# A change to a kernel

A Trainium2 kernel in raw Bass. Each change is traced through the code before it is run; then its result is given, and at the end why.

## The inputs

From the reference program:

~~~python
kernel_name = 'mk_flamingo_gated_d1_seqx_r4_7e94e8'
~~~

The reference program's inputs, by name, type and shape:

~~~text
x: float32 [4, 512, 512]
ctx_1024: float32 [4, 512, 256]
g_xattn: float32 [1]
g_ffn: float32 [1]
L0_xattn_Wq: float32 [128, 256]
L0_xattn_bq: float32 [128]
L0_xattn_Wk: float32 [128, 256]
L0_xattn_bk: float32 [128]
L0_ffn_gate_w: float32 [1408, 512]
L0_ffn_up_w: float32 [1408, 512]
L0_ffn_down_w: float32 [512, 1408]
L0_ffn_gate_s: float32 [1408]
L0_ffn_up_s: float32 [1408]
L0_ffn_down_s: float32 [512]
~~~

## The kernel

This version passes the check below.

~~~python
import concourse.bass as bass
from concourse import mybir
from concourse.alu_op_type import AluOpType as ALU
from contextlib import ExitStack
P = 128
B, S, C, D, F = 4, 512, 256, 128, 1408
T = S // P
CT = C // P
NU = F // P
NP = 3 * T
EPS = 1e-5
HI, LO = 0, 1
Q, K = 0, 1
GATE, UP, DOWN = 0, 1, 2
W3 = 3
WARM_UP = 18
DMA = 16
EVENTS = [("unit", 1), ("unit", 2), ("unit", 3), ("unit", 4), ("unit", 5), ("turn", (0, 1)),
          ("unit", 6), ("turn", (2,)), ("unit", 7), ("turn", (3,)), ("unit", 8), ("unit", 9), ("unit", 10),
          ("unit", NU)]
LAST_EVENTS = [e for e in EVENTS if e[0] == "unit" and e[1] < NU]
NE = len(EVENTS)
NTURN = sum(e[0] == "turn" for e in EVENTS)
STATS_AFTER, NORM_AFTER = 2, 4
def flamingo_kernel(nc, x, xT, ctxT, wqk, bqk, gates, w3, scales, down_s, out):
    f32, f32r, i32 = mybir.dt.float32, mybir.dt.float32r, mybir.dt.int32
    ACT = mybir.ActivationFunctionType
    AX = mybir.AxisListType
    ds = bass.ds
    x_rows = x.rearrange("b (t p) n -> b p t n", p=P)
    out_rows = out.rearrange("b (t p) n -> b p t n", p=P)
    xT_rows = xT.rearrange("b (k p) l -> b p k l", p=P)
    ctxT_rows = ctxT.rearrange("b (c p) s -> b p c s", p=P)
    with ExitStack() as stack:
        def sb(name, shape, dt=f32):
            return stack.enter_context(nc.sbuf_tensor(name, shape, dt))
        def sem(name):
            return stack.enter_context(nc.semaphore(name))
        X = sb("X", [P, B * T, S])
        Whi = sb("Whi", [P, W3, T * F], f32r)
        wraw = sb("wraw", [P, W3, F])
        actT = sb("actT", [P, 2, 2, T, S], f32r)
        mixT = sb("mixT", [P, 2, T, S], f32r)
        work = sb("work", [P, T, S])
        xraw = sb("xraw", [P, T, S])
        craw = sb("craw", [P, CT, S])
        csp = sb("csp", [P, 2, CT, S], f32r)
        qks = sb("qks", [P, 2, 2, S], f32r)
        wqs = sb("wqs", [P, 2, 2, CT, D], f32r)
        dsb = sb("dsb", [P, S])
        ident = sb("ident", [P, P])
        ones = sb("ones", [P, 1])
        half = sb("half", [P, T])
        zero = sb("zero", [P, 1])
        start = sb("start", [P, 2])
        epst = sb("epst", [P, T])
        bias = sb("bias", [P, 2])
        g2 = sb("g2", [P, 2])
        tg = sb("tg", [P, 2])
        usc = sb("usc", [P, 2, NU])
        st = sb("st", [P, T, 6])
        mv = sb("mv", [P, T, 2])
        ve = sb("ve", [P, T])
        rs = sb("rs", [P, T])
        ms = sb("ms", [P, T])
        s1 = sb("s1", [P, B * T])
        nb = sb("nb", [P, B * T])
        nmax = sb("nmax", [P, T])
        rsum = sb("rsum", [P, T])
        rinv = sb("rinv", [P, T])
        odd = sb("odd", [P, NP])
        oddp = sb("oddp", [P, 1])
        flag = sb("flag", [1, 1], i32)
        wqraw = work[:, 0, :]
        hid = work[:, 2:4, :]
        scaled = [work[:, 0, :], work[:, 1, :], wraw[:, 0, F - S:F], wraw[:, 1, F - S:F]]
        Whi_flat = Whi[:, :, :].rearrange("p m f -> p (m f)")
        wlo_gu = csp[:, :, :, :].rearrange("p a c s -> p (a c s)")
        wlo_dn = qks[:, :, :, :].rearrange("p a c s -> p (a c s)")
        actf = actT[:, :, :, :, :].rearrange("p e a k s -> p (e a k s)")
        Xf = X[:, :, :].rearrange("p t n -> p (t n)")
        def fl(ap):
            return ap.bitcast(f32)
        sc = stack.enter_context(nc.psum_tensor("sc", [P, T, S], f32))
        slot = stack.enter_context(nc.psum_tensor("slot", [P, 2, 2, S], f32))
        ctx_in, wqk_in, small_in, xt_in, x_in, const_in = (sem(n) for n in (
            "ctx_in", "wqk_in", "small_in", "xt_in", "x_in", "const_in"))
        w_in = [sem(f"w_in{n}") for n in range(W3)]
        ident_set, ident_ready = sem("ident_set"), sem("ident_ready")
        wqk_hi, wqk_lo, ctx_hi, ctx_lo = sem("wqk_hi"), sem("wqk_lo"), sem("ctx_hi"), sem("ctx_lo")
        proj_done, qk_hi, qk_lo = sem("proj_done"), sem("qk_hi"), sem("qk_lo")
        score_done, max_ready, exp_done, inv_ready, attn_ready = (sem(n) for n in (
            "score_done", "max_ready", "exp_done", "inv_ready", "attn_ready"))
        turned, turned_hi, turned_lo = sem("turned"), sem("turned_hi"), sem("turned_lo")
        xt_hi, xt_lo = sem("xt_hi"), sem("xt_lo")
        stats_raw, stats_ready, pool_step, scale_ready, tanh_ready = (sem(n) for n in (
            "stats_raw", "stats_ready", "pool_step", "scale_ready", "tanh_ready"))
        xt_scaled, const_set = sem("xt_scaled"), sem("const_set")
        shifted, mix_done, mix_free = sem("shifted"), sem("mix_done"), sem("mix_free")
        w_hi, w_checked, odd_summed, odd_total, flag_ready, dsb_ready = (sem(n) for n in (
            "w_hi", "w_checked", "odd_summed", "odd_total", "flag_ready", "dsb_ready"))
        stats2_raw, stats2_ready, rstd2_ready, normed = (sem(n) for n in (
            "stats2_raw", "stats2_ready", "rstd2_ready", "normed"))
        slot_ready, slot_free, silu_done, hid_hi, hid_lo, down_done = (sem(n) for n in (
            "slot_ready", "slot_free", "silu_done", "hid_hi", "hid_lo", "down_done"))
        out_free, bank_done, y_ready, y_last, y_out = (sem(n) for n in ("out_free", "bank_done", "y_ready", "y_last", "y_out"))
        raw_in, wlo_gu_ready, wlo_dn_ready = sem("raw_in"), sem("wlo_gu_ready"), sem("wlo_dn_ready")
        block = stack.enter_context(nc.Block())
        def by_weights(eng, program):
            eng.wait_ge(flag_ready, 1)
            some = eng.value_load(flag[0:1, 0:1], min_val=0, max_val=1)
            with eng.If(some > 0):
                program(True)
            with eng.Else():
                program(False)
        def events(b, last):
            for j, (kind, what) in enumerate(LAST_EVENTS if last else EVENTS):
                yield kind, what, b * NE + 1 + j, (1 + j) % 2
        @block.sync
        def _(sp):
            def load_piece(j, n):
                sp.dma_start(wraw[:, n, :], w3[ds(W3 * j + n, 1)].rearrange("o p f -> (o p) f")).then_inc(w_in[n], DMA)
            sp.dma_start(wqraw.rearrange("p (m c d) -> p m c d", m=2, c=CT),
                         wqk.rearrange("m (c p) d -> p m c d", p=P)).then_inc(wqk_in, DMA)
            sp.dma_start(craw[:, :, :], ctxT_rows[0]).then_inc(ctx_in, DMA)
            sp.dma_start(bias[:, :], bqk).then_inc(small_in, DMA)
            sp.dma_start(g2[:, :], gates.partition_broadcast(P)).then_inc(small_in, DMA)
            def load_context(b):
                sp.wait_ge(ctx_lo, b)
                sp.dma_start(craw[:, :, :], ctxT_rows[ds(b, 1)].rearrange("o p c s -> (o p) c s")).then_inc(ctx_in, DMA)
            def load_x(b):
                sp.wait_ge(x_in, b * DMA)
                sp.dma_start(Xf[:, ds(b * (T * S), T * S)].rearrange("p (t n) -> p t n", n=S),
                             x_rows[ds(b, 1)].rearrange("o p t n -> (o p) t n")).then_inc(x_in, DMA)
            def loads(b, more):
                if more:
                    load_context(b + 2)
                sp.wait_ge(xt_lo, (b + 1) * T)
                sp.dma_start(xraw[:, :, :], xT_rows[ds(b + 1, 1)].rearrange("o p k l -> (o p) k l")).then_inc(xt_in, DMA)
                for n in range(W3):
                    sp.wait_ge(w_checked, b * W3 + n + 1)
                    load_piece(b + 1, n)
                    if n == 0 and more:
                        load_x(b + 2)
            sp.dma_start(xraw[:, :, :], xT_rows[0]).then_inc(xt_in, DMA)
            load_context(1)
            sp.dma_start(X[:, 0:T, :], x_rows[0]).then_inc(x_in, DMA)
            load_piece(0, 0)
            sp.dma_start(usc[:, :, :].rearrange("p a u -> p (a u)"), scales).then_inc(const_in, DMA)
            sp.dma_start(dsb[:, :], down_s.partition_broadcast(P)).then_inc(const_in, DMA)
            load_piece(0, 1)
            load_piece(0, 2)
            load_x(1)
            with sp.Fori(0, B - 2) as b:
                loads(b, True)
            loads(B - 2, False)
            def phase_b(general):
                def raw_weights(b, i):
                    u, c = b * NU + i, (i % NU) * P
                    if not isinstance(b, int) or u > 0:
                        sp.wait_ge(wlo_dn_ready, u)
                    for m in (GATE, UP):
                        sp.dma_start(wraw[:, m, 0:T * P].rearrange("p (k c) -> p k c", c=P),
                                     w3[m * T:(m + 1) * T, :, c:c + P].rearrange("k p c -> p k c")).then_inc(raw_in, DMA)
                    for q in range(T):
                        at = (i % NU) * S + q * P
                        sp.dma_start(wraw[:, DOWN, q * P:(q + 1) * P],
                                     w3[DOWN * T + at // F, :, at % F:at % F + P]).then_inc(raw_in, DMA)
                def batch(b, last):
                    if general:
                        for kind, i, _, _ in events(b, last):
                            if kind == "unit":
                                raw_weights(b, i)
                    if not last:
                        sp.wait_ge(y_ready, (b + 1) * T)
                        sp.dma_start(out_rows[ds(b, 1)].rearrange("o p t n -> (o p) t n"),
                                     Xf[:, ds(b * (T * S), T * S)].rearrange("p (t n) -> p t n", n=S)).then_inc(y_out, DMA)
                    else:
                        for t, done, count in ((0, y_ready, b * T + 1), (1, y_last, 1), (2, y_ready, b * T + 2), (3, y_last, 2)):
                            sp.wait_ge(done, count)
                            sp.dma_start(out_rows[b][:, t, :], X[:, b * T + t, :]).then_inc(y_out, DMA)
                if general:
                    raw_weights(0, 0)
                with sp.Fori(0, B - 1) as b:
                    batch(b, False)
                batch(B - 1, True)
                sp.wait_ge(y_out, (B - 1 + T) * DMA)
            by_weights(sp, phase_b)
        @block.tensor
        def _(pe):
            MM = nc.tensor.matmul
            def project(b):
                pe.wait_ge(ctx_hi, b + 1)
                for m in (Q, K):
                    steps = [(wp, cp, c) for wp, cp in ((HI, HI), (LO, HI), (HI, LO)) for c in range(CT)]
                    for n, (wp, cp, c) in enumerate(steps):
                        if m == Q and n == 2 * CT:
                            pe.wait_ge(ctx_lo, b + 1)
                        last = MM(slot[:, 0, m, :], wqs[:, wp, m, c, :], csp[:, cp, c, :],
                                  start=(n == 0), stop=(n == len(steps) - 1))
                    last.then_inc(proj_done, 1)
            def scores(b):
                pe.wait_ge(qk_lo, 2 * b + 2)
                for t in range(T):
                    for n, (qp, kp) in enumerate(((HI, HI), (LO, HI), (HI, LO))):
                        last = MM(sc[:, t, :], qks[:, qp, Q, t * P:(t + 1) * P], qks[:, kp, K, :],
                                  start=(n == 0), stop=(n == 2))
                    last.then_inc(score_done, 1)
            def turn(bank, src, k):
                for t in range(T):
                    last = nc.tensor.transpose(bank[:, t * P:(t + 1) * P], src[:, t, k * P:(k + 1) * P], ident[:, :])
                return last
            def turn_attention(b):
                pe.wait_ge(attn_ready, (b + 1) * T)
                for k in range(T):
                    last = turn(sc[:, k, :], work, k)
                    if k % 2:
                        last.then_inc(turned, 1)
            def mix(b, t):
                pe.wait_ge(mix_free, b * T + t + 1)
                pe.wait_ge(xt_lo, b * T + t + 1)
                steps = ([(k, xp, HI) for k in range(T) for xp in (HI, LO)] + [(k, HI, LO) for k in range(T)])
                for n, (k, xp, ap) in enumerate(steps):
                    if t == 0 and k % 2 == 0 and xp == HI:
                        pe.wait_ge((turned_hi, turned_lo)[ap], 2 * b + k // 2 + 1)
                    last = MM(slot[:, 1, t % 2, :], actT[:, 0, xp, k, t * P:(t + 1) * P], mixT[:, ap, k, :],
                              start=(n == 0), stop=(n == len(steps) - 1))
                last.then_inc(mix_done, 1)
            pe.wait_ge(ident_ready, 2)
            for n in range(WARM_UP):
                MM(sc[:, 0, 0:P], ident[:, :], ident[:, :], start=True, stop=True)
            pe.wait_ge(wqk_lo, 1)
            project(0)
            scores(0)
            with pe.Fori(0, B - 1) as b:
                turn_attention(b)
                project(b + 1)
                mix(b, 0)
                scores(b + 1)
                for t in range(1, T):
                    mix(b, t)
            turn_attention(B - 1)
            mix(B - 1, 0)
            mix(B - 1, 1)
            pe.wait_ge(normed, T)
            for k in range(T):
                last = turn(sc[:, k, :], xraw, k)
                if k % 2:
                    last.then_inc(turned, 1)
            mix(B - 1, 2)
            mix(B - 1, 3)
            pe.wait_ge(odd_summed, 1)
            MM(slot[0:1, 0, 0, 0:1], oddp[:, 0:1], ones[:, 0:1], start=True, stop=True).then_inc(odd_total, 1)
            def phase_b(general):
                parts = ((HI, HI), (HI, LO), (LO, HI))[:3 if general else 2]
                def gate_up(b, i, s):
                    c, buf = (i % NU) * P, (b + 1 + i // NU) % 2
                    if general:
                        pe.wait_ge(wlo_gu_ready, b * NU + i + 1)
                    for m in (GATE, UP):
                        steps = [(k, wp, ap) for k in range(T) for wp, ap in parts]
                        for n, (k, wp, ap) in enumerate(steps):
                            w = Whi[:, m, k * F + c:k * F + c + P] if wp == HI else wlo_gu[:, (m * T + k) * P:(m * T + k + 1) * P]
                            last = MM(slot[:, s, m, :], w, actf[:, ds(buf * (2 * T * S) + (ap * T + k) * S, S)],
                                      start=(n == 0), stop=(n == len(steps) - 1))
                    last.then_inc(slot_ready, 1)
                def down(b, i, high_first):
                    by_tile = [(t, n) for t in range(T) for n in range(len(parts))]
                    pe.wait_ge(hid_hi if high_first else hid_lo, b * NU + i + 1)
                    if general:
                        pe.wait_ge(wlo_dn_ready, b * NU + i + 1)
                    for step, (t, n) in enumerate(sorted(by_tile, key=lambda tn: tn[1] > 0) if high_first else by_tile):
                        if i == 0 and n == 0:
                            pe.wait_ge(out_free, b * T + t + 1)
                        if high_first and step == T:
                            pe.wait_ge(hid_lo, b * NU + i + 1)
                        wp, hp = parts[n]
                        w = Whi[:, DOWN, i * S:(i + 1) * S] if wp == HI else wlo_dn[:, 0:S]
                        last = MM(sc[:, t, :], mixT[:, hp, i % T, t * P:(t + 1) * P], w,
                                  start=(i == 0 and n == 0), stop=(i == NU - 1 and n == len(parts) - 1))
                        if i == NU - 1 and n == len(parts) - 1:
                            last.then_inc(bank_done, 1)
                    if i < NU - 1:
                        last.then_inc(down_done, 1)
                def batch(b, last):
                    late = last and not general
                    for kind, what, e, s in events(b, last):
                        pe.wait_ge(slot_free, e + 1)
                        if kind == "unit":
                            gate_up(b, what, s)
                            if not (late and what == NU - 2):
                                for i in range(what - (2 if late and what == NU - 1 else 1), what):
                                    down(b, i, False)
                        else:
                            for n, k in enumerate(what):
                                if k == 0:
                                    pe.wait_ge(normed, (b + 2) * T)
                                turned_now = turn(slot[:, s, n, :], xraw, k)
                            turned_now.then_inc(slot_ready, 1)
                    if last:
                        down(b, NU - 1, True)
                pe.wait_ge(out_free, T)
                gate_up(0, 0, 0)
                pe.wait_ge(mix_free, B * T + 2)
                with pe.Fori(0, B - 1) as b:
                    batch(b, False)
                batch(B - 1, True)
            by_weights(pe, phase_b)
        @block.scalar
        def _(act):
            A = nc.scalar.activation
            def context_hi(b):
                act.wait_ge(ctx_in, (b + 1) * DMA)
                if not isinstance(b, int) or b > 0:
                    act.wait_ge(proj_done, 2 * b)
                A(csp[:, HI, :, :], craw[:, :, :], ACT.Copy).then_inc(ctx_hi, 1)
            def project_hi(b, which):
                for m in which:
                    act.wait_ge(proj_done, 2 * b + m + 1)
                    A(qks[:, HI, m, :], slot[:, 0, m, :], ACT.Identity, bias=bias[:, m:m + 1]).then_inc(qk_hi, 1)
            def exp(b):
                for t in range(T):
                    act.wait_ge(max_ready, b * T + t + 1)
                    A(work[:, t, :], sc[:, t, :], ACT.Exp, bias=nmax[:, t:t + 1],
                      accum_out=rsum[:, t:t + 1]).then_inc(exp_done, 1)
            def softmax(b):
                exp(b)
                for t in range(T):
                    act.wait_ge(inv_ready, 2 * b + t // 2 + 1)
                    A(work[:, t, :], work[:, t, :], ACT.Copy, scale=rinv[:, t:t + 1]).then_inc(attn_ready, 1)
            def turned_hi_half(b, h, dst):
                act.wait_ge(turned, 2 * b + h + 1)
                A(dst[:, 2 * h:2 * h + 2, :], sc[:, 2 * h:2 * h + 2, :], ACT.Copy).then_inc(turned_hi, 1)
            def shift(b, tiles):
                act.wait_ge(scale_ready, b + 1)
                for t in tiles:
                    row = Xf[:, ds(b * (T * S) + t * S, S)]
                    A(row, row, ACT.Identity, bias=nb[:, ds(b * T + t, 1)]).then_inc(shifted, 1)
            def weights_hi(j, n):
                act.wait_ge(w_in[n], (j + 1) * DMA)
                A(Whi_flat[:, ds((j * W3 + n) * F, F)], wraw[:, n, :], ACT.Copy).then_inc(w_hi, 1)
            act.wait_ge(wqk_in, DMA)
            A(wqs[:, HI, :, :, :].rearrange("p m c d -> p (m c d)"), wqraw, ACT.Copy).then_inc(wqk_hi, 1)
            context_hi(0)
            act.wait_ge(small_in, 2 * DMA)
            A(tg[:, :], g2[:, :], ACT.Tanh).then_inc(tanh_ready, 1)
            project_hi(0, (Q, K))
            context_hi(1)
            exp(0)
            weights_hi(0, 0)
            def attend(b, more, more2):
                for h in range(2):
                    turned_hi_half(b, h, mixT[:, HI])
                shift(b, (0,))
                if more:
                    project_hi(b + 1, (Q,))
                shift(b, (1,))
                if more:
                    project_hi(b + 1, (K,))
                if more2:
                    context_hi(b + 2)
                weights_hi(b, 1)
                shift(b, (2, 3))
                if more:
                    softmax(b + 1)
                weights_hi(b, 2)
                if more:
                    weights_hi(b + 1, 0)
            with act.Fori(0, B - 2) as b:
                attend(b, True, True)
            attend(B - 2, True, False)
            attend(B - 1, False, False)
            for h in range(2):
                turned_hi_half(B, h, actT[:, 1, HI])
            def phase_b(general):
                def unit(b, i, e, s):
                    act.wait_ge(slot_ready, e + 1)
                    A(craw[:, s, :], slot[:, s, GATE, :], ACT.Silu, scale=usc[:, GATE, i % NU:i % NU + 1]).then_inc(silu_done, 1)
                    act.wait_ge(slot_free, e + 3)
                    A(mixT[:, HI, (i % NU) % T, :], hid[:, s, :], ACT.Copy).then_inc(hid_hi, 1)
                def batch(b, last):
                    for kind, what, e, s in events(b, last):
                        if kind == "unit":
                            unit(b, what, e, s)
                        else:
                            act.wait_ge(slot_ready, e + 1)
                            A(actf[:, ds((b % 2) * (2 * T * S) + (HI * T + what[0]) * S, len(what) * S)],
                              slot[:, s, 0:len(what), :].rearrange("p k s -> p (k s)"), ACT.Copy).then_inc(turned_hi, 1)
                unit(0, 0, 0, 0)
                with act.Fori(0, B - 1) as b:
                    batch(b, False)
                batch(B - 1, True)
            by_weights(act, phase_b)
        @block.vector
        def _(dve):
            V = nc.vector
            def project_lo(b):
                for m in (Q, K):
                    dve.wait_ge(qk_hi, 2 * b + m + 1)
                    V.scalar_tensor_tensor(out=qks[:, LO, m, :], in0=slot[:, 0, m, :], scalar=bias[:, m:m + 1],
                                           in1=fl(qks[:, HI, m, :]), op0=ALU.add, op1=ALU.subtract).then_inc(qk_lo, 1)
            def row_stats(b, tiles, raw):
                for t in tiles:
                    V.bn_stats(st[:, t, :], Xf[:, ds(b * (T * S) + t * S, S)]).then_inc(raw, 1)
            def mean_variance(ready):
                for t in range(T):
                    last = V.bn_aggr(mv[:, t, :], st[:, t, :])
                last.then_inc(ready, 1)
            def softmax_max(b, n):
                for t in range(0, T, n):
                    dve.wait_ge(score_done, b * T + t + n)
                    V.tensor_reduce(nmax[:, t:t + n], sc[:, t:t + n, :], AX.X, ALU.max, negate=True).then_inc(max_ready, n)
            def inverse_sums(b, h):
                dve.wait_ge(exp_done, b * T + 2 * h + 2)
                V.reciprocal(rinv[:, 2 * h:2 * h + 2], rsum[:, 2 * h:2 * h + 2]).then_inc(inv_ready, 1)
            def turned_lo_half(b, h, dst, done, n):
                dve.wait_ge(turned_hi, 2 * b + h + 1)
                V.tensor_tensor(dst[:, LO, 2 * h:2 * h + 2, :], sc[:, 2 * h:2 * h + 2, :],
                                fl(dst[:, HI, 2 * h:2 * h + 2, :]), ALU.subtract).then_inc(done, n)
            def x1(b, t):
                dve.wait_ge(mix_done, b * T + t + 1)
                dve.wait_ge(shifted, b * T + t + 1)
                row = Xf[:, ds(b * (T * S) + t * S, S)]
                V.scalar_tensor_tensor(out=row, in0=slot[:, 1, t % 2, :], scalar=s1[:, ds(b * T + t, 1)],
                                       in1=row, op0=ALU.mult, op1=ALU.add).then_inc(mix_free, 1)
            def weights_check(j, n):
                dve.wait_ge(w_hi, j * W3 + n + 1)
                V.scalar_tensor_tensor(out=wraw[:, n, :], in0=wraw[:, n, :], scalar=1.0,
                                       in1=fl(Whi_flat[:, ds((j * W3 + n) * F, F)]), op0=ALU.mult, op1=ALU.not_equal,
                                       accum_out=odd[:, ds(j * W3 + n, 1)]).then_inc(w_checked, 1)
            def norm(b):
                dve.wait_ge(rstd2_ready, b + 1)
                for t in range(T):
                    V.tensor_scalar(xraw[:, t, :], Xf[:, ds(b * (T * S) + t * S, S)], mv[:, t, 0:1], rs[:, t:t + 1],
                                    ALU.subtract, ALU.mult).then_inc(normed, 1)
            dve.wait_ge(wqk_hi, 1)
            V.tensor_tensor(wqs[:, LO, :, :, :].rearrange("p m c d -> p (m c d)"), wqraw,
                            fl(wqs[:, HI, :, :, :].rearrange("p m c d -> p (m c d)")), ALU.subtract).then_inc(wqk_lo, 1)
            dve.wait_ge(ctx_hi, 1)
            V.tensor_tensor(csp[:, LO, :, :], craw[:, :, :], fl(csp[:, HI, :, :]), ALU.subtract).then_inc(ctx_lo, 1)
            project_lo(0)
            softmax_max(0, 1)
            for h in range(2):
                inverse_sums(0, h)
                dve.wait_ge(inv_ready, h + 1)
                for t in (2 * h, 2 * h + 1):
                    V.tensor_scalar(work[:, t, :], work[:, t, :], rinv[:, t:t + 1], None, ALU.mult).then_inc(attn_ready, 1)
            dve.wait_ge(x_in, DMA)
            row_stats(0, range(T), stats_raw)
            dve.wait_ge(stats_raw, T)
            mean_variance(stats_ready)
            weights_check(0, 0)
            def attend(b):
                for h in range(2):
                    turned_lo_half(b, h, mixT, turned_lo, 1)
                project_lo(b + 1)
                dve.wait_ge(x_in, (b + 2) * DMA)
                dve.wait_ge(scale_ready, b + 1)
                row_stats(b + 1, (0,), stats_raw)
                x1(b, 0)
                row_stats(b + 1, (1,), stats_raw)
                softmax_max(b + 1, 2)
                row_stats(b + 1, (2,), stats_raw)
                inverse_sums(b + 1, 0)
                row_stats(b + 1, (3,), stats_raw)
                inverse_sums(b + 1, 1)
                dve.wait_ge(stats_raw, (b + 2) * T)
                x1(b, 1)
                mean_variance(stats_ready)
                weights_check(b, 1)
                x1(b, 2)
                weights_check(b, 2)
                x1(b, 3)
            with dve.Fori(0, B - 2) as b:
                attend(b)
                weights_check(b + 1, 0)
            attend(B - 2)
            for h in range(2):
                turned_lo_half(B - 1, h, mixT, turned_lo, 1)
            weights_check(B - 1, 0)
            dve.wait_ge(scale_ready, B)
            row_stats(0, range(T), stats2_raw)
            dve.wait_ge(stats2_raw, T)
            mean_variance(stats2_ready)
            x1(B - 1, 0)
            dve.wait_ge(xt_lo, B * T)
            norm(0)
            x1(B - 1, 1)
            weights_check(B - 1, 1)
            for h in range(2):
                turned_lo_half(B, h, actT[:, 1], out_free, 2)
            weights_check(B - 1, 2)
            dve.wait_ge(w_checked, NP)
            V.reduce_sum(oddp[:, :], odd[:, :], AX.X).then_inc(odd_summed, 1)
            x1(B - 1, 2)
            x1(B - 1, 3)
            dve.wait_ge(odd_total, 1)
            V.tensor_scalar(flag[:, :], slot[0:1, 0, 0, 0:1], 0.0, None, ALU.is_gt).then_inc(flag_ready, 1)
            dve.wait_ge(const_in, 2 * DMA)
            V.tensor_scalar(dsb[:, :], dsb[:, :], tg[:, 1:2], None, ALU.mult).then_inc(dsb_ready, 1)
            def phase_b(general):
                def unit(b, i, e, s):
                    if not (isinstance(b, int) and b == 0 and i == 0):
                        dve.wait_ge(hid_lo, b * NU + i)
                    dve.wait_ge(silu_done, b * NU + i + 1)
                    V.scalar_tensor_tensor(out=hid[:, s, :], in0=slot[:, s, UP, :], scalar=usc[:, UP, i % NU:i % NU + 1],
                                           in1=craw[:, s, :], op0=ALU.mult, op1=ALU.mult).then_inc(slot_free, 1)
                    dve.wait_ge(hid_hi, b * NU + i + 1)
                    V.tensor_tensor(mixT[:, LO, (i % NU) % T, :], hid[:, s, :], fl(mixT[:, HI, (i % NU) % T, :]),
                                    ALU.subtract).then_inc(hid_lo, 1)
                def batch(b, last):
                    turns = 0
                    for kind, what, e, s in events(b, last):
                        if kind == "unit":
                            if what == STATS_AFTER + 1 and not last:
                                dve.wait_ge(stats2_raw, (b + 2) * T)
                            unit(b, what, e, s)
                            if what == STATS_AFTER and not last:
                                row_stats(b + 1, range(T), stats2_raw)
                            if what == STATS_AFTER + 1 and not last:
                                mean_variance(stats2_ready)
                            if what == NORM_AFTER and not last:
                                norm(b + 1)
                        else:
                            turns += 1
                            dve.wait_ge(turned_hi, 2 * (B + 1) + b * NTURN + turns)
                            at, n = (b % 2) * (2 * T * S), len(what) * S
                            V.tensor_tensor(actf[:, ds(at + (LO * T + what[0]) * S, n)],
                                            slot[:, s, 0:len(what), :].rearrange("p k s -> p (k s)"),
                                            fl(actf[:, ds(at + (HI * T + what[0]) * S, n)]), ALU.subtract).then_inc(slot_free, 1)
                    if not last:
                        for t in range(T):
                            dve.wait_ge(bank_done, b * T + t + 1)
                            V.tensor_tensor(scaled[t], sc[:, t, :], dsb[:, :], ALU.mult).then_inc(out_free, 1)
                    else:
                        dve.wait_ge(y_ready, b * T)
                        for n, t in enumerate((0, 2, 1, 3)):
                            dve.wait_ge(bank_done, b * T + t + 1)
                            V.tensor_tensor(scaled[t], sc[:, t, :], dsb[:, :], ALU.mult).then_inc(out_free, 1)
                            if t % 2:
                                dve.wait_ge(out_free, (b + 1) * T + n + 1)
                                V.tensor_tensor(X[:, b * T + t, :], X[:, b * T + t, :], scaled[t], ALU.add).then_inc(y_last, 1)
                unit(0, 0, 0, 0)
                dve.wait_ge(dsb_ready, 1)
                with dve.Fori(0, B - 1) as b:
                    batch(b, False)
                batch(B - 1, True)
            by_weights(dve, phase_b)
        @block.gpsimd
        def _(pool):
            G = nc.gpsimd
            G.memset(half[:, :], -0.5)
            G.memset(zero[:, :], 0.0).then_inc(const_set, 1)
            G.memset(epst[:, :], EPS).then_inc(const_set, 1)
            G.memset(ones[:, :], 1.0).then_inc(ident_ready, 1)
            G.memset(start[:, 0:1], 0.0).then_inc(mix_free, 2)
            G.memset(start[:, 1:2], 0.0).then_inc(slot_free, 2)
            G.memset(ident[:, :], 1.0).then_inc(ident_set, 1)
            pool.wait_ge(ident_set, 1)
            G.affine_select(out=ident[:, :], in_=ident[:, :], compare_op=ALU.is_equal, fill=0.0, base=0,
                            pattern=[[-1, P]], channel_multiplier=1).then_inc(ident_ready, 1)
            def split_x(b, t):
                cols = slice(t * P, (t + 1) * P)
                G.tensor_tensor(actT[:, 0, HI, :, cols], xraw[:, :, cols],
                                zero[:, 0:1].unsqueeze(1).to_broadcast([P, T, P]), ALU.add).then_inc(xt_hi, 1)
                pool.wait_ge(xt_hi, b * T + t + 1)
                G.tensor_tensor(actT[:, 0, LO, :, cols], xraw[:, :, cols], fl(actT[:, 0, HI, :, cols]),
                                ALU.subtract).then_inc(xt_lo, 1)
            def context_lo(b):
                pool.wait_ge(ctx_hi, b + 1)
                G.tensor_tensor(csp[:, LO, :, :], craw[:, :, :], fl(csp[:, HI, :, :]), ALU.subtract).then_inc(ctx_lo, 1)
            def rstd(step):
                G.tensor_tensor(ve[:, :], mv[:, :, 1], epst[:, :], ALU.add).then_inc(pool_step, 1)
                pool.wait_ge(pool_step, step)
                return G.tensor_tensor(rs[:, :], ve[:, :], half[:, :], ALU.pow)
            def scale_x(b):
                pool.wait_ge(stats_ready, b + 1)
                rstd(2 * b + 1).then_inc(pool_step, 1)
                G.tensor_scalar(ms[:, :], mv[:, :, 0], -1.0, None, ALU.mult)
                pool.wait_ge(pool_step, 2 * b + 2)
                G.tensor_tensor(s1[:, ds(b * T, T)], rs[:, :], tg[:, 0:1].to_broadcast([P, T]), ALU.mult).then_inc(xt_scaled, 1)
                pool.wait_ge(xt_scaled, b + 1)
                G.tensor_tensor(nb[:, ds(b * T, T)], ms[:, :], s1[:, ds(b * T, T)], ALU.mult).then_inc(scale_ready, 1)
            pool.wait_ge(const_set, 2)
            pool.wait_ge(xt_in, DMA)
            split_x(0, 0)
            split_x(0, 1)
            context_lo(1)
            split_x(0, 2)
            split_x(0, 3)
            pool.wait_ge(tanh_ready, 1)
            scale_x(0)
            def attend(b, more2):
                pool.wait_ge(xt_in, (b + 2) * DMA)
                for t in range(T):
                    pool.wait_ge(mix_done, b * T + t + 1)
                    split_x(b + 1, t)
                    if t == 0:
                        if more2:
                            context_lo(b + 2)
                        scale_x(b + 1)
            with pool.Fori(0, B - 2) as b:
                attend(b, True)
            attend(B - 2, False)
            def rstd2(b):
                pool.wait_ge(stats2_ready, b + 1)
                rstd(2 * B + b + 1).then_inc(rstd2_ready, 1)
            rstd2(0)
            def phase_b(general):
                def low_weights(b, i):
                    u, c = b * NU + i, (i % NU) * P
                    pool.wait_ge(raw_in, (u + 1) * (2 + T) * DMA)
                    if not isinstance(b, int) or u > 0:
                        pool.wait_ge(silu_done, u)
                    for m in (GATE, UP):
                        last = G.tensor_tensor(wlo_gu[:, m * T * P:(m + 1) * T * P].rearrange("p (k c) -> p k c", c=P),
                                               wraw[:, m, 0:T * P].rearrange("p (k c) -> p k c", c=P),
                                               fl(Whi[:, m, :]).rearrange("p (k f) -> p k f", f=F)[:, :, c:c + P], ALU.subtract)
                    last.then_inc(wlo_gu_ready, 1)
                    if i == NU:
                        pool.wait_ge(bank_done, (b + 1) * T)
                    elif i > 0:
                        pool.wait_ge(down_done, b * (NU - 1) + i)
                    G.tensor_tensor(wlo_dn[:, 0:S], wraw[:, DOWN, 0:S], fl(Whi[:, DOWN, (i % NU) * S:(i % NU + 1) * S]),
                                    ALU.subtract).then_inc(wlo_dn_ready, 1)
                def batch(b, last):
                    for kind, what, e, s in events(b, last):
                        if kind == "unit":
                            if general:
                                low_weights(b, what)
                            if what == STATS_AFTER + 2 and not last:
                                rstd2(b + 1)
                    for n, t in enumerate((0, 2) if last else range(T)):
                        pool.wait_ge(out_free, (b + 1) * T + n + 1)
                        row = Xf[:, ds(b * (T * S) + t * S, S)]
                        G.tensor_tensor(row, row, scaled[t], ALU.add).then_inc(y_ready, 1)
                if general:
                    low_weights(0, 0)
                with pool.Fori(0, B - 1) as b:
                    batch(b, False)
                batch(B - 1, True)
            by_weights(pool, phase_b)
def kernel(**inputs):
    import numpy as np
    import concourse.bacc as bacc
    from concourse.bass_utils import run_bass_kernel_spmd
    a = {k: np.asarray(v) for k, v in inputs.items()}
    def rows(w, tiles):
        return w.reshape(tiles, P, -1).transpose(1, 0, 2).reshape(P, -1)
    arrays = {
        "x": a["x"],
        "xT": a["x"].transpose(0, 2, 1),
        "ctxT": a["ctx_1024"].transpose(0, 2, 1),
        "wqk": np.stack([a["L0_xattn_Wq"].T, a["L0_xattn_Wk"].T]),
        "bqk": np.stack([a["L0_xattn_bq"], a["L0_xattn_bk"]], axis=1),
        "gates": np.concatenate([a["g_xattn"], a["g_ffn"]]),
        "w3": np.concatenate([rows(a[f"L0_ffn_{w}_w"].T, n).reshape(P, T, F).transpose(1, 0, 2)
                              for w, n in (("gate", T), ("up", T), ("down", NU))]),
        "scales": np.concatenate([a["L0_ffn_gate_s"].reshape(NU, P).T, a["L0_ffn_up_s"].reshape(NU, P).T], axis=1),
        "down_s": a["L0_ffn_down_s"],
    }
    arrays = {k: np.ascontiguousarray(v) for k, v in arrays.items()}
    nc = bacc.Bacc("TRN2", target_bir_lowering=False, num_devices=1)
    args = [nc.dram_tensor(k, v.shape, mybir.dt.from_np(v.dtype), kind="ExternalInput").ap() for k, v in arrays.items()]
    out = nc.dram_tensor("out", (B, S, S), mybir.dt.float32, kind="ExternalOutput").ap()
    flamingo_kernel(nc, *args, out)
    return run_bass_kernel_spmd(nc, [arrays], core_ids=[0]).results[0]["out"]
~~~

## The check

Each version is built for the chip and then run in the instruction-level simulator with its race detector on. The run must end, and the outputs must be finite and agree with the reference within bounds. A version can fail by a data race, a semaphore race, a deadlock, NaN or inf, wrong values, a read of memory that it has not written, or a refusal by the build. The simulator fills memory that was never written with NaN and refuses most reads of bytes that still belong to an earlier tile. The race detector takes semaphore waits and drains, with what follows from them, as order. Queue order serves between TensorE's matmuls and transposes, except in the row-tile case below; on another engine it does not order a compute instruction's write after an earlier compute instruction's read, whatever the distance. It also counts as data races, when nothing orders them, two engines on one PSUM bank and 32-partition quadrant, reads included; two matmuls from different row tiles of one tiling mode into one bank and quadrant; and two Pool instructions in which different Q7 cores both read or both write the same 16 partitions, the cores being counted from each operand's start partition. A wait on an engine's compute instruction covers its earlier compute instructions. Most reads of SBUF or PSUM bytes last written under another tensor's name are refused, padding included.

## Change 1, to the kernel above

~~~diff
--- before.py
+++ after.py
@@ -96,7 +96,7 @@
         stats_raw, stats_ready, pool_step, scale_ready, tanh_ready = (sem(n) for n in (
             "stats_raw", "stats_ready", "pool_step", "scale_ready", "tanh_ready"))
         xt_scaled, const_set = sem("xt_scaled"), sem("const_set")
-        shifted, mix_done, mix_free = sem("shifted"), sem("mix_done"), sem("mix_free")
+        x1_added, shifted, mix_done, mix_free = sem("x1_added"), sem("shifted"), sem("mix_done"), sem("mix_free")
         w_hi, w_checked, odd_summed, odd_total, flag_ready, dsb_ready = (sem(n) for n in (
             "w_hi", "w_checked", "odd_summed", "odd_total", "flag_ready", "dsb_ready"))
         stats2_raw, stats2_ready, rstd2_ready, normed = (sem(n) for n in (
@@ -242,27 +242,34 @@
             turn_attention(B - 1)
             mix(B - 1, 0)
             mix(B - 1, 1)
+            mix(B - 1, 2)
+            mix(B - 1, 3)
             pe.wait_ge(normed, T)
             for k in range(T):
                 last = turn(sc[:, k, :], xraw, k)
                 if k % 2:
                     last.then_inc(turned, 1)
-            mix(B - 1, 2)
-            mix(B - 1, 3)
             pe.wait_ge(odd_summed, 1)
             MM(slot[0:1, 0, 0, 0:1], oddp[:, 0:1], ones[:, 0:1], start=True, stop=True).then_inc(odd_total, 1)
             def phase_b(general):
                 parts = ((HI, HI), (HI, LO), (LO, HI))[:3 if general else 2]
-                def gate_up(b, i, s):
+                def gate_up(b, i, s, first=False):
                     c, buf = (i % NU) * P, (b + 1 + i // NU) % 2
                     if general:
                         pe.wait_ge(wlo_gu_ready, b * NU + i + 1)
-                    for m in (GATE, UP):
-                        steps = [(k, wp, ap) for k in range(T) for wp, ap in parts]
-                        for n, (k, wp, ap) in enumerate(steps):
-                            w = Whi[:, m, k * F + c:k * F + c + P] if wp == HI else wlo_gu[:, (m * T + k) * P:(m * T + k + 1) * P]
-                            last = MM(slot[:, s, m, :], w, actf[:, ds(buf * (2 * T * S) + (ap * T + k) * S, S)],
-                                      start=(n == 0), stop=(n == len(steps) - 1))
+                    steps = [(m, k, n) for m in (GATE, UP) for k in range(T) for n in range(len(parts))]
+                    if first:
+                        steps.sort(key=lambda step: (step[2], step[1]))
+                    for m, k, n in steps:
+                        wp, ap = parts[n]
+                        if first and m == GATE and k % 2 == 0 and n < 2:
+                            if ap == HI:
+                                pe.wait_ge(turned_hi, 2 * B + k // 2 + 1)
+                            else:
+                                pe.wait_ge(out_free, k + 2)
+                        w = Whi[:, m, k * F + c:k * F + c + P] if wp == HI else wlo_gu[:, (m * T + k) * P:(m * T + k + 1) * P]
+                        last = MM(slot[:, s, m, :], w, actf[:, ds(buf * (2 * T * S) + (ap * T + k) * S, S)],
+                                  start=(k == 0 and n == 0), stop=(k == T - 1 and n == len(parts) - 1))
                     last.then_inc(slot_ready, 1)
                 def down(b, i, high_first):
                     by_tile = [(t, n) for t in range(T) for n in range(len(parts))]
@@ -299,8 +306,7 @@
                             turned_now.then_inc(slot_ready, 1)
                     if last:
                         down(b, NU - 1, True)
-                pe.wait_ge(out_free, T)
-                gate_up(0, 0, 0)
+                gate_up(0, 0, 0, first=True)
                 pe.wait_ge(mix_free, B * T + 2)
                 with pe.Fori(0, B - 1) as b:
                     batch(b, False)
@@ -360,8 +366,8 @@
                 if more2:
                     context_hi(b + 2)
                 weights_hi(b, 1)
-                shift(b, (2, 3))
                 if more:
+                    shift(b, (2, 3))
                     softmax(b + 1)
                 weights_hi(b, 2)
                 if more:
@@ -370,6 +376,12 @@
                 attend(b, True, True)
             attend(B - 2, True, False)
             attend(B - 1, False, False)
+            def scaled_mix(t):
+                act.wait_ge(mix_done, (B - 1) * T + t + 1)
+                A(work[:, t - 2, :], slot[:, 1, t % 2, :], ACT.Identity, bias=nb[:, (B - 1) * T + t:(B - 1) * T + t + 1],
+                  scale=s1[:, (B - 1) * T + t:(B - 1) * T + t + 1]).then_inc(mix_free, 1)
+            scaled_mix(2)
+            scaled_mix(3)
             for h in range(2):
                 turned_hi_half(B, h, actT[:, 1, HI])
             def phase_b(general):
@@ -478,24 +490,22 @@
             for h in range(2):
                 turned_lo_half(B - 1, h, mixT, turned_lo, 1)
             weights_check(B - 1, 0)
+            x1(B - 1, 0)
             dve.wait_ge(scale_ready, B)
             row_stats(0, range(T), stats2_raw)
             dve.wait_ge(stats2_raw, T)
             mean_variance(stats2_ready)
-            x1(B - 1, 0)
+            x1(B - 1, 1)
+            weights_check(B - 1, 1)
             dve.wait_ge(xt_lo, B * T)
             norm(0)
-            x1(B - 1, 1)
-            weights_check(B - 1, 1)
-            for h in range(2):
-                turned_lo_half(B, h, actT[:, 1], out_free, 2)
             weights_check(B - 1, 2)
             dve.wait_ge(w_checked, NP)
             V.reduce_sum(oddp[:, :], odd[:, :], AX.X).then_inc(odd_summed, 1)
-            x1(B - 1, 2)
-            x1(B - 1, 3)
+            turned_lo_half(B, 0, actT[:, 1], out_free, 2)
             dve.wait_ge(odd_total, 1)
             V.tensor_scalar(flag[:, :], slot[0:1, 0, 0, 0:1], 0.0, None, ALU.is_gt).then_inc(flag_ready, 1)
+            turned_lo_half(B, 1, actT[:, 1], out_free, 2)
             dve.wait_ge(const_in, 2 * DMA)
             V.tensor_scalar(dsb[:, :], dsb[:, :], tg[:, 1:2], None, ALU.mult).then_inc(dsb_ready, 1)
             def phase_b(general):
@@ -542,6 +552,7 @@
                                 V.tensor_tensor(X[:, b * T + t, :], X[:, b * T + t, :], scaled[t], ALU.add).then_inc(y_last, 1)
                 unit(0, 0, 0, 0)
                 dve.wait_ge(dsb_ready, 1)
+                dve.wait_ge(x1_added, 2)
                 with dve.Fori(0, B - 1) as b:
                     batch(b, False)
                 batch(B - 1, True)
@@ -606,6 +617,10 @@
                 pool.wait_ge(stats2_ready, b + 1)
                 rstd(2 * B + b + 1).then_inc(rstd2_ready, 1)
             rstd2(0)
+            for t in (2, 3):
+                pool.wait_ge(mix_free, (B - 1) * T + t + 1 + 2)
+                row = X[:, (B - 1) * T + t, :]
+                G.tensor_tensor(row, row, work[:, t - 2, :], ALU.add).then_inc(x1_added, 1)
             def phase_b(general):
                 def low_weights(b, i):
                     u, c = b * NU + i, (i % NU) * P
~~~

### Trace

1. Hunks in order.
   - New semaphore `x1_added`.
   - PE: `mix(B-1,2)` and `mix(B-1,3)` move ahead of `wait_ge(normed, T)` and of the transposes into `sc`.
   - PE: `gate_up` gains `first`, with steps sorted by part and k, and waits on `turned_hi` and `out_free` per half.
   - PE: the standalone `wait_ge(out_free, T)` is gone.
   - ACT: `shift(b,(2,3))` is skipped for b=3.
   - ACT: `scaled_mix(2)` and `scaled_mix(3)` read `slot[:,1,0]` and `slot[:,1,1]`, write `work[:,0]` and `work[:,1]`, and increment `mix_free`.
   - DVE: the tail is reordered, `x1(3,2)` and `x1(3,3)` are dropped, and a wait `x1_added >= 2` is added.
   - Pool: two adds of `work` into X rows 14 and 15, after waits on `mix_free`.

2. Arithmetic of the new split. The old result was slot*s1 + (x + nb). The new one is (slot*s1 + nb) on ACT, then an add to X on Pool. It is the same sum with different rounding. `b*T+t` is 14 and 15, and `s1` and `nb` have 16 columns, so the slices fit. ACT takes [P,1] pointer operands and may read PSUM. Pool touches only SBUF here.

3. Are `s1` and `nb` written when ACT reads them? `shift(3,(0,))` waited `scale_ready >= 4`. That increment sits on the `nb` write, which followed a wait on `xt_scaled`, so both are covered.

4. Who else uses `work[:,0:2]`? PE transposed it in `turn_attention(3)`, and ACT waited `turned >= 8` in `turned_hi_half(3,1)`, whose increment is on the last transpose. Later writers are the DVE `scaled[t]` results, held back by `wait_ge(x1_added, 2)`. `unit(0,0)` writes `hid`, which is `work[:,2:4]`, a disjoint range. Overwriting is ordered.

5. The `shifted` counts: b=0..2 give 12, and b=3 gives 13 and 14. The remaining `x1(3,0)` and `x1(3,1)` wait for 13 and 14, so both are reachable. `x1(3,0)` now precedes DVE's `scale_ready` wait, but `shifted >= 13` comes from ACT after `scale_ready >= 4`, which carries `s1`.

6. `gate_up` with `first`. The sort gives n=0 for k=0..3 (GATE, UP), then n=1, then n=2. At n=0 (ap HI) k=0 waits `turned_hi >= 9` and k=2 waits 10. At n=1 (ap LO) k=0 waits `out_free >= 2` and k=2 waits 4. The two `turned_lo_half(B,h)` calls add 2 each, giving 2 and 4. GATE comes first at every k, so UP inherits the waits. Start is at k=0,n=0 and stop at k=3 with the last part, each bank holding one open group. After this call `out_free` is 4, so `down` with t+1 up to 4 is met. This hunk holds.

7. `mix_free` by hand. Pool's memset gives 2. DVE `x1` for b=0..2 adds 12, giving 14. PE `mix(3,0)` waits 13 and `mix(3,1)` waits 14. `mix(3,2)` waits 15: only `x1(3,0)` can supply it, because `scaled_mix(2)` needs `mix_done >= 15`, that is `mix(3,2)` itself.

8. `mix(3,3)` waits `mix_free >= 16`. It writes `slot[:,1,1,:]`, which `x1(3,1)` must have read first. Who can supply the 16th? One source is DVE `x1(3,1)`. The other is ACT `scaled_mix(2)`, which waits `mix_done >= 15` and then increments the same semaphore. Once `x1(3,0)` has made it 15 and `mix(3,2)` has completed, nothing in that chain mentions `x1(3,1)`.

9. Does another wait order `scaled_mix(2)` after `x1(3,1)`? ACT's queue before it is `shift(3,(0,))`, `shift(3,(1,))`, `weights_hi(3,1)`, `weights_hi(3,2)`. The last waits `w_in[2] >= 64`; SP issued that load after `w_checked >= 9`, which is `weights_check(2,2)`, executed inside DVE's `attend(2)`. `weights_hi(3,1)` needs `w_checked >= 8`. Both lie before `x1(3,1)`.

10. Does PE order it? `mix(3,2)` waits `mix_free >= 15` and `xt_lo >= 15`. Pool's `split_x(3,t)` waits on `mix_done` for batch 2 only. Neither involves `x1(3,1)`. On DVE, `x1(3,0)` is followed by `wait_ge(scale_ready, B)`, four `bn_stats`, a wait on `stats2_raw`, four `bn_aggr`, and only then `x1(3,1)`. During that stretch PE can run the twelve matmuls of `mix(3,2)` and ACT can increment. The increments of DVE and ACT are unordered, and either satisfies the wait for 16.

11. Consequence: if ACT's increment arrives first, `mix(3,3)` overwrites `slot[:,1,1]` before or while DVE reads it. That is also a PSUM conflict on one bank. The root is the shared counter, and even a run where DVE is early has a wait that two unordered increments can meet. In the unchanged kernel all post-memset `mix_free` increments came from DVE, in its order.

12. Pool's waits are 17 and 18. 18 needs every increment. 17 can be met by `x1(3,0)`, `scaled_mix(2)` and `scaled_mix(3)` without `x1(3,1)`; the `work[:,0]` data is then present anyway, though the counter is again ambiguous.

13. Deadlock check for the tail: `norm(0)` needs Pool's `rstd2(0)`, which precedes the new Pool adds. PE then transposes, ACT copies after `scaled_mix(3)`, and DVE continues with `turned_lo_half(B,0)`. `odd_total` needs `odd_summed`, issued before that half. No cycle. PE enters the general branch only after `flag_ready`, so `slot[:,0,0]` is not overwritten before the flag read.

14. Weighing: spaces, operands, values and termination hold. The fault is the wait `mix_free >= 16`, which the unordered increments of `x1(3,1)` and `scaled_mix(2)` can each meet. It is present on every schedule for an ordering checker, while the data conflict on `slot[:,1,1]` follows from it. The forecast is a semaphore race, with a data race as the nearest alternative label.

Verdict before the run: it fails with a semaphore race (chance of passing: 7 in 100).

### Result

The version failed with a semaphore race.

~~~text
SemaphoreRace: Activation (I-2803) increments semaphore 138:mix_free from 16 to 17 and is not ordered after PE (I-651)'s wait for it >= 16, which can be met by DVE (I-3432) (incremented it to 16) and also by this update: on hardware the wait may pass after either.
~~~

## Trying a fix

Steps 7 to 9 already found it: Activation (I-2803) is the `mix_free` increment of `scaled_mix(2)`, DVE (I-3432) that of `x1(3,1)`, and PE (I-651) the wait for 16 in `mix(3,3)`. The ACT increments need a counter of their own, which also mends Pool's ambiguous waits for 17 and 18.

~~~diff
--- before.py
+++ after.py
@@ -98,4 +98,5 @@
         xt_scaled, const_set = sem("xt_scaled"), sem("const_set")
         x1_added, shifted, mix_done, mix_free = sem("x1_added"), sem("shifted"), sem("mix_done"), sem("mix_free")
+        mix_scaled = sem("mix_scaled")
         w_hi, w_checked, odd_summed, odd_total, flag_ready, dsb_ready = (sem(n) for n in (
             "w_hi", "w_checked", "odd_summed", "odd_total", "flag_ready", "dsb_ready"))
@@ -308,5 +309,5 @@
                         down(b, NU - 1, True)
                 gate_up(0, 0, 0, first=True)
-                pe.wait_ge(mix_free, B * T + 2)
+                pe.wait_ge(mix_scaled, 2)
                 with pe.Fori(0, B - 1) as b:
                     batch(b, False)
@@ -380,5 +381,5 @@
                 act.wait_ge(mix_done, (B - 1) * T + t + 1)
                 A(work[:, t - 2, :], slot[:, 1, t % 2, :], ACT.Identity, bias=nb[:, (B - 1) * T + t:(B - 1) * T + t + 1],
-                  scale=s1[:, (B - 1) * T + t:(B - 1) * T + t + 1]).then_inc(mix_free, 1)
+                  scale=s1[:, (B - 1) * T + t:(B - 1) * T + t + 1]).then_inc(mix_scaled, 1)
             scaled_mix(2)
             scaled_mix(3)
@@ -619,5 +620,5 @@
             rstd2(0)
             for t in (2, 3):
-                pool.wait_ge(mix_free, (B - 1) * T + t + 1 + 2)
+                pool.wait_ge(mix_scaled, t - 1)
                 row = X[:, (B - 1) * T + t, :]
                 G.tensor_tensor(row, row, work[:, t - 2, :], ALU.add).then_inc(x1_added, 1)
~~~

`mix_free` now ends at 16, made of 2 from the memset and 14 from DVE, so only `x1(3,1)` can supply the increment that `mix(3,3)` needs. `mix_scaled` reaches 2 from ACT alone; Pool waits for 1 and 2, and PE waits for 2 before it reuses the `slot[:, 1]` banks. One semaphore is added to about 64. The remaining risk is a second fault in the reordered tail; its counts, banks and `work` reuse were traced without finding one. Chance of passing: 90 in 100.

The patched version passed the check.

The pass confirms that a counter of its own for the ACT increments cures the fault, though not on a chip, where the patched version was not run. PE, ACT and Pool keep the moved work, and no extra wait is added. The cause's "Pool's ambiguous waits for 17 and 18" is half false: 18 needed all the increments, so 17 alone was ambiguous. No run tested that wait separately.

## Why change 1 failed

The rule is the race detector's: a wait must not be one that an increment ordered neither after the wait nor after the increments it counts could also meet. `scaled_mix(2)` waited only for `mix_done`. Before the change DVE made every `mix_free` increment after the memset, in its own order.

A chip could be harmed (not run). With ACT first, PE may write the bank that DVE has yet to read or is reading. If DVE reads later, it finds the sums of `mix(3,3)` in place of those of `mix(3,1)`, and no error need be raised. If the two accesses meet in one bank and quadrant, the Trainium skill's PSUM page says that the read mostly returns wrong data and that the hardware raises a collision error.

The trace in hindsight. Steps 8 to 10 decided it and hold: they look for a wait that would put `scaled_mix(2)` after `x1(B - 1, 1)`, through ACT's weight loads, PE and Pool, and find none.

The result settles the label that step 14 left open: the semaphore race is what was reported. The ambiguity at Pool's 17 in step 12 is real too; the patched version does not have it, because Pool waits there on `mix_scaled`. The overwrite of `slot[:, 1, 1, :]` is not shown by the message, where DVE's increment came first.

To carry over. When a change moves some releases of a counted semaphore to another engine, list every increment in order and, for each wait value, ask whether the new engine's increment can arrive before the release that the wait is meant for.
